# A change to a kernel

A Trainium2 kernel in raw Bass. Each change is traced through the code before it is run; then its result is given, and at the end why.

## The inputs

From the reference program:

~~~python
kernel_name = 'mk_gnn_preln_d2_gnn_r8_2d8234'
_drawn_inputs = setup_inputs
def setup_inputs(seed: int=0):
    np.random.seed(seed)
    _w = jnp.asarray
    def _rec_inputs():
        import jax
        import jax.numpy as jnp
        _gk = jax.random.key(seed)
        x = -8.776e-05 + 1 * jax.random.normal(jax.random.fold_in(_gk, 1), (6250, 512), jnp.float32)
        src = jax.random.randint(jax.random.fold_in(_gk, 2), (100000,), 0, 6250, jnp.int32)
        dst = jnp.minimum((6250 * jax.random.uniform(jax.random.fold_in(_gk, 3), (100000,)) ** 2.0).astype(jnp.int32), 49999)
        _o = jnp.argsort(dst, stable=True)
        src = src[_o]
        dst = dst[_o]
        return (x, src, dst)
    x, src, dst = _rec_inputs()
    def _L0_gnn_setup():
        import jax, jax.numpy as jnp
        import numpy as np
        N_NODES = 1250
        N_EDGES = 20000
        D_IN = 512
        D_OUT = 512
        key = jax.random.key(seed)
        k1, k2, k3 = jax.random.split(key, 3)
        x = jax.random.normal(k1, (N_NODES, D_IN), dtype=jnp.float32)
        W = jax.random.normal(k2, (D_IN, D_OUT), dtype=jnp.float32) * (1.0 / np.sqrt(D_IN))
        b = jnp.zeros((D_OUT,), dtype=jnp.float32)
        edge_index = jax.random.randint(k3, (2, N_EDGES), 0, N_NODES, dtype=jnp.int32)
        return {'x': x, 'W': W, 'b': b, 'edge_index': edge_index}
    _L0_gnn_all = _L0_gnn_setup()
    _L0_gnn_in = {k: v for k, v in _L0_gnn_all.items() if k in ('W', 'b')}
    del _L0_gnn_all
    def _L1_gnn_setup():
        import jax, jax.numpy as jnp
        import numpy as np
        LN_EPS = 1e-05
        key = jax.random.key(seed)
        k1, k2, k3, k4 = jax.random.split(key, 4)
        N, D, E = (1250, 512, 18750)
        scale = 1.0 / np.sqrt(D)
        return {'node_feature': jax.random.normal(k1, (N, D), dtype=jnp.float32), 'edge_index': jax.random.randint(k2, (2, E), 0, N, dtype=jnp.int64), 'ln_gamma': jnp.ones((D,), dtype=jnp.float32), 'ln_beta': jnp.zeros((D,), dtype=jnp.float32), 'w_l': jax.random.normal(k3, (D, D), dtype=jnp.float32) * scale, 'b_l': jnp.zeros((D,), dtype=jnp.float32), 'w_r': jax.random.normal(k4, (D, D), dtype=jnp.float32) * scale}
    _L1_gnn_all = _L1_gnn_setup()
    _L1_gnn_in = {k: v for k, v in _L1_gnn_all.items() if k in ('ln_gamma', 'ln_beta', 'w_l', 'b_l', 'w_r')}
    del _L1_gnn_all
    return {'x': x, 'src': src, 'dst': dst, 'L0_gnn_W': _L0_gnn_in['W'], 'L0_gnn_b': _L0_gnn_in['b'], 'L1_gnn_ln_gamma': _L1_gnn_in['ln_gamma'], 'L1_gnn_ln_beta': _L1_gnn_in['ln_beta'], 'L1_gnn_w_l': _L1_gnn_in['w_l'], 'L1_gnn_b_l': _L1_gnn_in['b_l'], 'L1_gnn_w_r': _L1_gnn_in['w_r']}
def setup_inputs(seed=0):
    import zlib
    import numpy as np
    out = dict(_drawn_inputs(seed))
    spreads = {'L0_gnn_b': (0.0, 0.1),
     'L1_gnn_ln_gamma': (1.0, 0.2),
     'L1_gnn_ln_beta': (0.0, 0.1),
     'L1_gnn_b_l': (0.0, 0.1)}
    factors = {}
    for name, (base, spread) in spreads.items():
        noise = np.random.default_rng([zlib.crc32(name.encode()), seed]).standard_normal(out[name].shape)
        drawn = base * np.exp(spread * noise) if base else spread * noise
        out[name] = jnp.asarray(drawn.astype(out[name].dtype))
    for name, factor in factors.items():
        out[name] = (out[name] * factor).astype(out[name].dtype)
    return out
~~~

## The kernel

This version passes the check below. Parts that the changes do not touch are left out, as marked.

~~~python
from contextlib import ExitStack
import concourse.bass as bass
from concourse import mybir
ALU = mybir.AluOpType
ACT = mybir.ActivationFunctionType
F32 = mybir.dt.float32
F16 = mybir.dt.float16
I32 = mybir.dt.int32
U32 = mybir.dt.uint32
P = 128
QUAD = 4
RING = 16
RQ = RING // QUAD
SQ = 8
EPS = 1e-5
UP = 2048.0
HIST_COLS = 40
X_GROUP = 7
def ds(start, size):
    return bass.ds(start, size)
def gnn_kernel(nc, x, src, dst, W0, b0, gamma, beta, w_l, b_l, w_r, out):
    N, D = x.shape
    E = src.shape[0]
    KC = D // P
    NT = (N + P - 1) // P
    LAST = N - (NT - 1) * P
    NB = (E + P - 1) // P
    FULLB = E // P
    BC = (NB + P - 1) // P
    NQ = (NB + QUAD - 1) // QUAD
    STEPS = NQ + NT - 1
    GROUPS = (NB + RING - 1) // RING
    HP = 125
# ... lines 34 to 40 stand in the diff
    with ExitStack() as ctx:
        def sb(name, shape, dt):
            return ctx.enter_context(nc.sbuf_tensor(name, shape, dt))
        def bank(name):
            return ctx.enter_context(nc.psum_tensor(name, [P, 512], F32))
        def sem(name):
            return ctx.enter_context(nc.semaphore(name))
        nodes = sb("nodes", [P, NT * D], F32)
        nodes16 = nodes[:, :].bitcast(F16)
        ring = sb("ring", [P, RING * 2 * D], F16)
        sel = sb("sel", [P, SQ * QUAD * P], F16)
        weights = sb("weights", [P, 3 * KC * D], F32)
        w0_sb, wl_sb, wr_sb = (weights[:, n * KC * D:(n + 1) * KC * D] for n in range(3))
        b0_sb = sb("b0_sb", [P, D], F32)
        Bl = sb("Bl", [P, D], F32)
        Br = sb("Br", [P, D], F32)
        work = sb("work", [P, 13 * D], F32)
# ... lines 58 to 70 stand in the diff
        iotaf = sb("iotaf", [P, P], F32)
        tile0 = sb("tile0", [P, NT], F32)
        thr = sb("thr", [P, 1], F32)
        ident = sb("ident", [P, P], F32)
        ident16 = sb("ident16", [P, P], F16)
        zero16 = sb("zero16", [P, 2], F16)
        iota_t = sb("iota_t", [P, P], F32)
        absd = sb("absd", [P, 2 * QUAD * P], F16)
        eps = sb("eps", [P, 1], F32)
        one_c = sb("one_c", [P, 1], F32)
        gcol = sb("gcol", [P, KC], F32)
        bcol = sb("bcol", [P, KC], F32)
        cnt = sb("cnt", [P, NT], F32)
        cols = sb("cols", [P, 12, NT], F32)
        deg, sdeg, dinv, sdx, rstd0, scale0, bias0, dinv_up, cinv_up, has, sum0, ssq0 = (cols[:, n, :] for n in range(12))
# ... lines 86 to 92 stand in the diff
        natf = weights[:, 0:2 * BC * P]
        d125 = work[:, 0:HC].bitcast(I32)
        dig_i = work[:, HC:3 * HC].bitcast(I32)
# ... lines 96 to 101 stand in the diff
        last_lane = work[:, 12 * D + 2 * P:12 * D + 3 * P]
        wnat = work[:, 4 * D:12 * D]
        nmean0 = bias0
        aggp = ctx.enter_context(nc.psum_tensor("aggp", [P, 2 * 512], F32))
        trp, outp, ztp, misc, misc2 = (bank(n) for n in ("trp", "outp", "ztp", "misc", "misc2"))
        outs = (outp, misc)
        ld_d125, ld_nat, ld_w, ld_small = (sem(n) for n in ("ld_d125", "ld_nat", "ld_w", "ld_small"))
        ld_x = [sem(f"ld_x{g}") for g in range(XG)]
        consts, natz, nat_cast, nat_tr, nat_cp = (sem(n) for n in ("consts", "natz", "nat_cast", "nat_tr", "nat_cp"))
        digits, oh_made, oh_used, hist, iota_ok = (sem(n) for n in ("digits", "oh_made", "oh_used", "hist", "iota_ok"))
        dchain, cnt_ok, deg_ok, sdeg_ok, mean_ok, var_ok, sdx_ok, scale_ok = (
            sem(n) for n in ("dchain", "cnt_ok", "deg_ok", "sdeg_ok", "mean_ok", "var_ok", "sdx_ok", "scale_ok"))
        bcast, be_ok, be_row, meta = (sem(n) for n in ("bcast", "be_ok", "be_row", "meta"))
        t_made, hi_made, hip_made, split0, t1_stored = (sem(n) for n in ("t_made", "hi_made", "hip_made", "split0", "t1_stored"))
        wl_ld, w_tr, w_cp, beta_made, bias_mm, w_done = (
            sem(n) for n in ("wl_ld", "w_tr", "w_cp", "beta_made", "bias_mm", "w_done"))
        got = [[sem(f"got{l}_{j}") for j in range(RING)] for l in range(2)]
        def two(name):
            return [sem(f"{name}{l}") for l in range(2)]
        idx_set, idx_read = two("idx_set"), two("idx_read")
        arrived, freed, s_free, s_ready, s_abs, s_iota = (
            two(n) for n in ("arrived", "freed", "s_free", "s_ready", "s_abs", "s_iota"))
        agg_done, agg_out, agg_tr, aggT_ok, mm_done, mm_read, tin_ld, tin_used, res_ok = (
            two(n) for n in ("agg_done", "agg_out", "agg_tr", "aggT_ok", "mm_done", "mm_read", "tin_ld", "tin_used", "res_ok"))
        v1_ok, sd1_ok, v2_ok, sd2_ok, z_ok, z_tr, zT_ok, split_ok, t2_stored, zT_stored = (
# ... lines 127 to 134 stand in the diff
            sp.wait_ge(natz, 2)
            whole = (BC - 1) * P
            for nat, e in ((natd, dst), (nats, src)):
                sp.dma_start(nat[:, 0:whole].rearrange("p (c l) -> p c l", l=P),
                             e[0:whole * P].rearrange("(c p l) -> p c l", p=P, l=P)).then_inc(ld_nat, 16)
                sp.dma_start(nat[0:FULLB - whole, whole:whole + P],
                             e[whole * P:FULLB * P].rearrange("(p l) -> p l", l=P)).then_inc(ld_nat, 16)
                sp.dma_start(nat[FULLB - whole:NB - whole, whole:whole + E - FULLB * P],
                             e[FULLB * P:E].rearrange("(p l) -> p l", p=1)).then_inc(ld_nat, 16)
            sp.dma_start(b0_sb[:, :], b0.rearrange("(a d) -> a d", a=1).broadcast_to((P, D))).then_inc(ld_small, 16)
            sp.dma_start(Br[:, :], b_l.rearrange("(a d) -> a d", a=1).broadcast_to((P, D))).then_inc(ld_small, 16)
            with nc.allow_non_contiguous_dma("512 numbers, once"):
                sp.dma_start(gcol[:, :], gamma.rearrange("(c p) -> p c", p=P)).then_inc(ld_small, 16)
                sp.dma_start(bcol[:, :], beta.rearrange("(c p) -> p c", p=P)).then_inc(ld_small, 16)
            for g in range(XG):
                t0 = g * X_GROUP
                n = X_GROUP if g < XG - 1 else X_GROUP - 1
                sp.dma_start(nodes[:, t0 * D:(t0 + n) * D].rearrange("p (t d) -> p t d", d=D),
                             x[t0 * P:(t0 + n) * P, :].rearrange("(t p) d -> p t d", p=P)).then_inc(ld_x[g], 16)
                if g == XG - 1:
                    sp.wait_ge(consts, 1)
                    sp.dma_start(nodes[0:LAST, (NT - 1) * D:NT * D], x[(NT - 1) * P:N, :]).then_inc(ld_x[g], 16)
            sp.wait_ge(hist, 1)
            sp.dma_start(w0_sb[:, :].rearrange("p (c n) -> p c n", n=D),
                         W0.rearrange("(c p) n -> p c n", p=P)).then_inc(ld_w, 16)
# ... lines 160 to 170 stand in the diff
                    for j in range(RING):
                        sp.wait_ge(got[l][j], g * 16 + 16)
                        if j % QUAD == QUAD - 1:
                            sp.sem_inc(arrived[l], 1)
        @block.gpsimd
        def _(pool):
            pool.iota(iotaf[:, :], [[1, P]], base=0, channel_multiplier=0,
                      allow_small_or_imprecise_dtypes=True).then_inc(iota_ok, 1)
            pool.memset(natd, -1).then_inc(natz, 1)
            pool.memset(nats, 0).then_inc(natz, 1)
            pool.memset(nodes[:, (NT - 1) * D:NT * D], 0.0).then_inc(consts, 1)
            for t, v in ((ident, 0.0), (ident16, 0.0), (zero16, 0.0), (onesf, 1.0), (last_lane, 1.0), (eps, EPS), (one_c, 1.0)):
                pool.memset(t[:, :], v).then_inc(consts, 1)
            pool.iota(tile0[:, :], [[P, NT]], base=0, channel_multiplier=0,
                      allow_small_or_imprecise_dtypes=True).then_inc(consts, 1)
            pool.iota(thr[:, :], [[0, 1]], base=P, channel_multiplier=P,
                      allow_small_or_imprecise_dtypes=True).then_inc(consts, 1)
            pool.wait_ge(consts, 10)
            for m in (ident, ident16):
                pool.affine_select(out=m[:, :], in_=m[:, :], compare_op=ALU.not_equal, fill=1.0,
# ... lines 191 to 203 stand in the diff
                    pool.wait_ge(arrived[0], NQ)
                    pool.wait_ge(s_free[0], STEPS + SQ)
                pool.sem_inc(freed[l], RQ)
                def gather_round(g, q):
                    for j in range(RING):
                        if j % QUAD == 0:
                            pool.wait_ge(freed[l], g * RQ + (j // QUAD + 1))
                            pool.sem_inc(passed, 1)
                        if j == 0:
                            pool.tensor_copy(idx[:, q * RING:(q + 1) * RING], srcT[:, ds(g * RING, RING)]).then_inc(idx_set[l], 1)
                            pool.wait_ge(idx_set[l], g + 1)
                            pool.sem_inc(passed, 1)
                        c = q * RING + j
                        pool.indirect_dma_start(
                            out=ring[:, j * 2 * D:(j + 1) * 2 * D], out_offset=None, in_=table[l],
                            in_offset=bass.IndirectOffsetOnAxis(ap=idx[:, c:c + 1], axis=0)).then_inc(got[l][j], 16)
                assert GROUPS % 2 == 1
                with pool.Fori(0, GROUPS - 1, 2) as g:
# ... lines 222 to 224 left out
        def live(T, back, count=NT):
            return not isinstance(T, int) or 0 <= T - back < count
        def tiles(eng, body, first, drain):
            for T in range(first):
                body(T, T % 2)
            assert NT % 2 == 1 and first % 2 == 0
            with eng.Fori(first, NT - 1, 2) as T:
                body(T, 0)
                body(T + 1, 1)
            for T in range(NT - 1, NT + drain):
                body(T, T % 2)
        @block.scalar
        def _(act):
            act.wait_ge(iota_ok, 1)
            nc.scalar.activation(iotax[:, NT * HIST_COLS:].rearrange("p (v c) -> p v c", c=HIST_COLS),
                                 iotaf[:, :].rearrange("p (v c) -> p v c", c=1).broadcast_to((P, P, HIST_COLS)),
                                 ACT.Copy).then_inc(digits, 1)
# ... lines 242 to 254 stand in the diff
                unused = passes[0] % 2 * 512
                if passes[0] >= 2:
                    act.wait_ge(var_ok, passes[0] - 1)
# ... lines 258 to 264 stand in the diff
                    summed(T, ACT.Copy, sum0)
                act.wait_ge(var_ok, passes[0])
                nc.scalar.activation(nmean0[:, t0:t0 + X_GROUP], sum0[:, t0:t0 + X_GROUP], ACT.Copy,
                                     scale=-1.0 / D).then_inc(mean_ok, 1)
                act.wait_ge(mean_ok, g + 1)
                for T in range(t0, t0 + X_GROUP):
                    summed(T, ACT.Square, ssq0, bias=nmean0[:, T:T + 1])
            act.wait_ge(var_ok, 2 * NT)
            nc.scalar.activation(sdx, ssq0, ACT.Sqrt, bias=eps[:, :], scale=1.0 / D).then_inc(sdx_ok, 1)
            act.wait_ge(deg_ok, 1)
# ... lines 275 to 290 stand in the diff
                hi = act.value_load(be_i[0:1, ds(T + 1, 1)], min_val=0, max_val=NQ - 1)
                nc.scalar.activation(iota_t[:, :], iotaf[:, :], ACT.Identity, bias=tile0[:, ds(T, 1)]).then_inc(s_iota[l], 1)
                act.wait_ge(s_iota[l], T + 1)
                with act.Fori(lo, hi + 1) as qd:
                    act.wait_ge(s_free[l], qd + T + 1)
                    o = ((qd + T) & 1) * (QUAD * P)
                    for j in range(QUAD):
                        ins = nc.scalar.activation(absd[:, ds(o + j * P, P)], iota_t[:, :], ACT.Abs,
                                                   bias=dstT[:, ds(qd * QUAD + j, 1)], scale=-1.0)
                    ins.then_inc(s_abs[l], 1)
                    act.wait_ge(s_abs[l], qd + T + 1)
# ... lines 302 to 337 stand in the diff
                    act.wait_ge(mm_done[1], T - 1)
                if live(T, 1):
                    act.wait_ge(tin_ld[1], T * 16)
                act.dma_start(xin[:, q * D:(q + 1) * D], xT_dram[ds(T * P, P), :]).then_inc(tin_ld[1], 16)
            def store_out(T, q):
                act.wait_ge(res_ok[1], T + 1)
                if live(T, 1):
                    act.wait_ge(out_stored, T * 16)
                rows = LAST if isinstance(T, int) and T == NT - 1 else P
                act.dma_start(out[ds(T * P, rows), :], res[0:rows, q * D:(q + 1) * D]).then_inc(out_stored, 16)
            def second_phase(T, q):
                if live(T, 2):
                    load_xT(T - 2, q)
                if live(T, 5):
                    store_out(T - 5, 1 - q)
# ... lines 353 to 359 stand in the diff
        @block.tensor
# ... lines 361 to 374 stand in the diff
                v = onehot[0:HP, o:o + OH].rearrange("p (v c) -> p v c", c=HIST_COLS)
                for c in range(HIST_COLS):
# ... lines 377 to 382 stand in the diff
            pe.matmul(misc[0:1, 0:NT], be_c[0:NT, :], ident[0:NT, 0:NT], start=True, stop=True,
                      skip_group_check=True).then_inc(be_row, 1)
            pe.wait_ge(ld_w, 16)
            pe.wait_ge(split0, NT)
            def turn_weights():
                pe.wait_ge(wl_ld, 32)
                for n in range(2):
                    for c in range(KC):
                        k = n * KC + c
                        if k >= 2:
                            pe.wait_ge(w_cp, k - 1)
                        for r in range(KC):
                            o = (n * KC + r) * D + c * P
                            mm = pe.transpose((ztp, outp)[k % 2][:, r * P:(r + 1) * P], wnat[:, o:o + P], ident[:, :])
# ... lines 397 to 399 left out
                for w, bk in ((wl_sb, misc), (wr_sb, misc2)):
                    for c in range(KC):
                        mm = pe.matmul(bk[:, :], beta_b[:, c * P:(c + 1) * P], w[:, c * D:(c + 1) * D],
                                       start=(c == 0), stop=(c == KC - 1))
                    mm.then_inc(bias_mm, 1)
            def gathered(l, T, q):
                a = aggp[:, q * 512:(q + 1) * 512]
                lo = pe.value_load(be_i[0:1, ds(T, 1)], min_val=0, max_val=NQ - 1)
                hi = pe.value_load(be_i[0:1, ds(T + 1, 1)], min_val=0, max_val=NQ - 1)
                if live(T, 2):
                    pe.wait_ge(agg_out[l], T - 1)
                def quad(qd, first):
                    pe.wait_ge(arrived[l], qd + 1)
                    pe.wait_ge(s_ready[l], qd + T + 1)
                    o = ((qd + T) & (SQ - 1)) * (QUAD * P)
                    r = (qd & (RQ - 1)) * (QUAD * 2 * D)
                    for j in range(QUAD):
                        s = sel[:, ds(o + j * P, P)]
                        mm = pe.matmul(a, s, ring[:, ds(r + j * 2 * D, D)], start=first and j == 0, stop=False,
# ... lines 419 to 421 left out
                        mm = pe.matmul(a, s, ring[:, ds(r + j * 2 * D + D, D)], start=False, stop=False,
# ... lines 423 to 425 left out
                with pe.If(lo < hi):
                    with pe.Fori(lo + 1, hi + 1) as qd:
                        quad(qd, False)
                if l == 0:
                    pe.matmul(a, ident16[:, :], nodes16[:, ds(T * 2 * D, D)], start=False, stop=False, skip_group_check=True)
                    mm = pe.matmul(a, ident16[:, :], nodes16[:, ds(T * 2 * D + D, D)], start=False, stop=True,
# ... lines 432 to 434 left out
                mm.then_inc(agg_done[l], 1)
            def turn_agg(l, T, q):
                pe.wait_ge(agg_out[l], T + 1)
                if live(T, 1):
                    pe.wait_ge(aggT_ok[l], T)
                for c in range(KC):
                    mm = pe.transpose(trp[:, c * P:(c + 1) * P], agg[:, q * D + c * P:q * D + (c + 1) * P], ident[:, :])
                mm.then_inc(agg_tr[l], 1)
            def project(l, T, q, w, more=None):
# ... lines 444 to 446 left out
                if live(T, 2):
                    pe.wait_ge(mm_read[l], T - 1)
                out2 = outs[q]
                for c in range(KC):
                    mm = pe.matmul(out2[:, :], aggT[:, c * P:(c + 1) * P], w[:, c * D:(c + 1) * D],
                                   start=(c == 0), stop=(c == KC - 1 and more is None))
                if more is not None:
                    pe.wait_ge(tin_ld[l], T * 16 + 16)
                    for c in range(KC):
                        mm = pe.matmul(out2[:, :], xin[:, q * D + c * P:q * D + (c + 1) * P], more[:, c * D:(c + 1) * D],
# ... lines 457 to 463 stand in the diff
                    mm = pe.transpose(ztp[:, c * P:(c + 1) * P], zs[:, c * P:(c + 1) * P], ident[:, :])
                mm.then_inc(z_tr, 1)
# ... lines 466 to 473 stand in the diff
                    turn_agg(0, T - 1, 1 - q)
            def second_phase(T, q):
                if live(T, 0):
                    gathered(1, T, q)
                if live(T, 2):
                    project(1, T - 2, q, wl_sb, wr_sb)
# ... lines 480 to 486 stand in the diff
        @block.vector
        def _(dve):
            v = nc.vector
            link_n = [0]
            def link(ins, sem_=dchain):
                link_n[0] += 1
                ins.then_inc(dchain, 1)
                dve.wait_ge(dchain, link_n[0])
# ... lines 495 to 500 left out
            v.tensor_scalar(dig_i[0:HP, 0:HC], d125[0:HP, :], 7, None, ALU.arith_shift_right).then_inc(digits, 1)
# ... lines 502 to 505 left out
            for k in range(CHUNKS):
# ... lines 507 to 509 left out
                for a, n, d0 in ((0, NT, 0), (NT, P, HC)):
                    ins = v.tensor_tensor(
                        onehot[0:HP, o + a * HIST_COLS:o + (a + n) * HIST_COLS].rearrange("p (v c) -> p v c", c=HIST_COLS),
                        dig[0:HP, d0 + k * HIST_COLS:d0 + (k + 1) * HIST_COLS].rearrange("p (a c) -> p a c", a=1).broadcast_to((HP, n, HIST_COLS)),
                        iotax[0:HP, a * HIST_COLS:(a + n) * HIST_COLS].rearrange("p (v c) -> p v c", c=HIST_COLS),
                        ALU.is_equal)
                ins.then_inc(oh_made, 1)
            dve.wait_ge(sdx_ok, 1)
            link(v.reciprocal(rstd0, sdx))
            link(v.tensor_scalar(rstd0, rstd0, UP, None, ALU.mult))
            dve.wait_ge(oh_used, CHUNKS)
# ... lines 521 to 527 stand in the diff
            v.tensor_scalar(deg, cnt[:, :], 1.0, None, ALU.add).then_inc(deg_ok, 1)
            dve.wait_ge(be_row, 1)
            v.tensor_copy(be_i[0:1, 1:NT + 1], misc[0:1, 0:NT]).then_inc(be_row, 1)
            dve.wait_ge(sdeg_ok, 1)
            link(v.reciprocal(dinv, sdeg))
            link(v.tensor_tensor(scale0, rstd0, dinv, ALU.mult))
            v.tensor_tensor(bias0, nmean0, scale0, ALU.mult).then_inc(scale_ok, 1)
            link(v.tensor_scalar(dinv_up, dinv, 1.0 / UP, None, ALU.mult))
            link(v.tensor_scalar(has, cnt[:, :], 1.0, None, ALU.min))
            link(v.tensor_scalar(cinv_up, cnt[:, :], 1.0, None, ALU.max))
            link(v.reciprocal(cinv_up, cinv_up))
# ... lines 539 to 561 stand in the diff
                for n, w in enumerate((wl_sb, wr_sb)):
                    for c in range(KC):
                        k = n * KC + c
                        dve.wait_ge(w_tr, k + 1)
                        v.tensor_copy(w[:, c * D:(c + 1) * D], (ztp, outp)[k % 2][:, :]).then_inc(w_cp, 1)
                dve.wait_ge(ld_small, 64)
                for c in range(KC):
                    v.tensor_scalar(beta_b[:, c * P:(c + 1) * P], onesf, bcol[:, c:c + 1], None,
                                    ALU.mult).then_inc(beta_made, 1)
                dve.wait_ge(bias_mm, 2)
                link(v.tensor_copy(Bl[:, :], misc[:, :]))
                link(v.tensor_tensor(Br[:, :], misc2[:, :], Br[:, :], ALU.add))
                for w, up in ((wl_sb, 1.0), (wr_sb, 1.0 / UP)):
                    for c in range(KC):
                        v.tensor_scalar(w[:, c * D:(c + 1) * D], w[:, c * D:(c + 1) * D], gcol[:, c:c + 1], up,
                                        ALU.mult, ALU.mult).then_inc(w_done, 1)
            def evacuate(l, T, q, by):
                dve.wait_ge(agg_done[l], T + 1)
                if live(T, 2):
                    dve.wait_ge(agg_tr[l], T - 1)
                v.tensor_scalar(agg[:, q * D:(q + 1) * D], aggp[:, q * 512:(q + 1) * 512], by[:, ds(T, 1)], None,
                                ALU.mult).then_inc(agg_out[l], 1)
            def copy_aggT(l, T):
                dve.wait_ge(agg_tr[l], T + 1)
# ... lines 586 to 646 stand in the diff
                dve.wait_ge(mm_done[1], T + 1)
                v.scalar_tensor_tensor(act_sum, Bl[:, :], has[:, ds(T, 1)], outs[q][:, :], ALU.mult, ALU.add).then_inc(mm_read[1], 1)
                dve.wait_ge(mm_read[1], T + 1)
                v.tensor_tensor(x1, act_sum, Br[:, :], ALU.add).then_inc(tin_used[1], 1)
                dve.wait_ge(tin_used[1], T + 1)
                if live(T, 2):
                    dve.wait_ge(out_stored, (T - 1) * 16)
                else:
                    dve.wait_ge(t2_stored, NT * 16)
                v.scalar_tensor_tensor(res[:, q * D:(q + 1) * D], x1, 0.0, nodes[:, ds(T * D, D)], ALU.max,
                                       ALU.add).then_inc(res_ok[1], 1)
            def second_phase(T, q):
                if live(T, 0):
                    evacuate(1, T, q, cinv_up)
                if live(T, 3):
                    result(T - 3, 1 - q)
                if live(T, 1):
                    copy_aggT(1, T - 1)
            copy_weights()
            tiles(dve, first_phase, 6, 4)
            tiles(dve, second_phase, 6, 3)
# ... lines 668 to 684 left out
~~~

## The check

Each version is built for the chip and then run in the instruction-level simulator with its race detector on. The run must end, and the outputs must be finite and agree with the reference within bounds. A version can fail by a data race, a semaphore race, a deadlock, NaN or inf, wrong values, a read of memory that it has not written, or a refusal by the build. The simulator fills memory that was never written with NaN and refuses most reads of bytes that still belong to an earlier tile.

## Change 1, to the kernel above

~~~diff
--- before.py
+++ after.py
@@ -34,7 +34,9 @@
     HC = E // HP
     CHUNKS = HC // HIST_COLS
     XG = NT // X_GROUP
+    T1_CUTS = [*range(0, NT - 5, 6), NT - 2, NT]
     DIG = NT + P
+    assert 2 * BC <= CHUNKS
     assert HP * HC == E and CHUNKS * HIST_COLS == HC and XG * X_GROUP == NT and D == 512
     table = [nc.dram_tensor(f"table{n}", [NT * P, 2 * D], F16, kind="Internal").ap() for n in range(2)]
     xT_dram = nc.dram_tensor("xT_dram", [NT * P, D], F32, kind="Internal").ap()
@@ -58,13 +60,13 @@
         def wk(n):
             return work[:, n * D:(n + 1) * D]
         agg = work[:, 0:2 * D]
-        aggT, act_sum, x1, g1, zs = wk(2), wk(3), wk(4), wk(5), wk(6)
+        aggT, act_sum, x1, zs = wk(2), wk(3), wk(4), wk(6)
+        g1 = work[:, 4 * D:6 * D]
         zT = work[:, 7 * D:9 * D]
         beta_b = act_sum
         stage = work[:, 9 * D:11 * D].bitcast(F16)
         res = work[:, 9 * D:11 * D]
         xin = work[:, 11 * D:13 * D]
-        t32 = work[:, 0:4 * D]
         dstT = sb("dstT", [P, NQ * QUAD], F32)
         srcT = sb("srcT", [P, NQ * QUAD], U32)
         idx = sb("idx", [P, 2 * RING], U32)
@@ -86,7 +88,7 @@
         be_c = sb("be_c", [P, 1], F32)
         be_i = sb("be_i", [1, NT + 1], I32)
         st = sb("st", [P, 12], F32)
-        mv = sb("mv", [P, 4], F32)
+        mv = sb("mv", [P, 8], F32)
         rs = sb("rs", [P, 12], F32)
         natd = sel[:, 0:2 * BC * P].bitcast(I32)
         nats = sel[:, 2 * BC * P:4 * BC * P].bitcast(I32)
@@ -96,6 +98,7 @@
         dig = work[:, 3 * HC:4 * HC].bitcast(F16)
         iotax = weights[:, KC * D:KC * D + DIG * HIST_COLS // 2].bitcast(F16)
         onehot = ring[:, :]
+        t32 = ring[:, :].bitcast(F32)
         OH = DIG * HIST_COLS
         hcnt = work[0:NT, 12 * D:12 * D + P]
         onesf = work[:, 12 * D + P:12 * D + 2 * P]
@@ -127,8 +130,10 @@
             sem(n) for n in ("v1_ok", "sd1_ok", "v2_ok", "sd2_ok", "z_ok", "z_tr", "zT_ok", "split_ok", "t2_stored", "zT_stored"))
         out_stored = sem("out_stored")
         passed, passed_v = sem("passed"), sem("passed_v")
-        vchain = sem("vchain")
+        va, vb = sem("va"), sem("vb")
         block = ctx.enter_context(nc.Block())
+        def t32_of(q):
+            return t32[:, q * D:(q + 1) * D]
         @block.sync
         def _(sp):
             sp.dma_start(d125[0:HP, :], dst.rearrange("(p c) -> p c", p=HP)).then_inc(ld_d125, 16)
@@ -160,11 +165,10 @@
             for n, w in enumerate((w_l, w_r)):
                 sp.dma_start(wnat[:, n * KC * D:(n + 1) * KC * D].rearrange("p (c n) -> p c n", n=D),
                              w.rearrange("(c p) n -> p c n", p=P)).then_inc(wl_ld, 16)
-            for g in range(XG):
-                sp.wait_ge(split0, X_GROUP * (g + 1))
-                t0 = g * X_GROUP
-                sp.dma_start(table[0][t0 * P:(t0 + X_GROUP) * P, :].rearrange("(t p) c -> p t c", p=P),
-                             nodes16[:, t0 * 2 * D:(t0 + X_GROUP) * 2 * D].rearrange("p (t c) -> p t c", c=2 * D)
+            for t0, t1 in zip(T1_CUTS, T1_CUTS[1:]):
+                sp.wait_ge(split0, t1)
+                sp.dma_start(table[0][t0 * P:t1 * P, :].rearrange("(t p) c -> p t c", p=P),
+                             nodes16[:, t0 * 2 * D:t1 * 2 * D].rearrange("p (t c) -> p t c", c=2 * D)
                              ).then_inc(t1_stored, 16)
             for l in range(2):
                 with sp.Fori(0, GROUPS) as g:
@@ -191,13 +195,14 @@
                                    base=0, pattern=[[-1, P]], channel_multiplier=1).then_inc(consts, 1)
             pool.affine_select(out=last_lane[:, :], in_=last_lane[:, :], compare_op=ALU.is_ge, fill=0.0,
                                base=-(P - 1), pattern=[[0, P]], channel_multiplier=1).then_inc(consts, 1)
-            with pool.Fori(0, NT // 4) as four:
-                T = four * 4 + 3
-                pool.wait_ge(t_made, T + 1)
-                pool.tensor_copy(nodes16[:, ds(T * 2 * D, D)], t32[:, 3 * D:4 * D]).then_inc(hip_made, 1)
+            with pool.Fori(0, NT // 8) as eight:
+                for h in range(2):
+                    T = eight * 8 + h * 4 + 3
+                    pool.wait_ge(t_made, T + 1)
+                    pool.tensor_copy(nodes16[:, ds(T * 2 * D, D)], t32_of(h * 4 + 3)).then_inc(hip_made, 1)
             for l in range(2):
                 if l == 0:
-                    pool.wait_ge(t1_stored, 16 * XG)
+                    pool.wait_ge(t1_stored, 16 * (len(T1_CUTS) - 1))
                     pool.wait_ge(meta, 2)
                 else:
                     pool.wait_ge(t2_stored, 16 * NT)
@@ -242,13 +247,12 @@
             act.wait_ge(ld_nat, 96)
             nc.scalar.activation(natf[:, 0:BC * P], natd, ACT.Copy).then_inc(nat_cast, 1)
             nc.scalar.activation(natf[:, BC * P:2 * BC * P], nats, ACT.Copy).then_inc(nat_cast, 1)
-            for k in range(2 * BC):
-                bk = (trp, ztp)[k % 2]
+            def copy_edges(k):
                 act.wait_ge(nat_tr, k + 1)
                 to = dstT if k < BC else srcT
                 b = (k % BC) * P
                 n = min(P, NQ * QUAD - b)
-                nc.scalar.activation(to[:, b:b + n], bk[:, 0:n], ACT.Copy).then_inc(nat_cp, 1)
+                nc.scalar.activation(to[:, b:b + n], (trp, ztp)[k % 2][:, 0:n], ACT.Copy).then_inc(nat_cp, 1)
             act.wait_ge(consts, 13)
             passes = [0]
             def summed(T, func, into, **more):
@@ -258,7 +262,11 @@
                 passes[0] += 1
                 nc.scalar.activation(aggp[:, unused:unused + D], nodes[:, T * D:(T + 1) * D], func,
                                      accum_out=into[:, T:T + 1], **more).then_inc(var_ok, 1)
+            assert XG >= BC
             for g in range(XG):
+                if g < BC:
+                    copy_edges(2 * g)
+                    copy_edges(2 * g + 1)
                 act.wait_ge(ld_x[g], 32 if g == XG - 1 else 16)
                 t0 = g * X_GROUP
                 for T in range(t0, t0 + X_GROUP):
@@ -275,16 +283,16 @@
             nc.scalar.activation(sdeg, deg, ACT.Sqrt).then_inc(sdeg_ok, 1)
             act.wait_ge(scale_ok, 1)
             def scaled(T, q):
-                if live(T, 4):
-                    act.wait_ge(split0, T - 3)
-                nc.scalar.activation(t32[:, q * D:(q + 1) * D], nodes[:, ds(T * D, D)], ACT.Relu,
+                if live(T, 8):
+                    act.wait_ge(split0, T - 7)
+                nc.scalar.activation(t32_of(q), nodes[:, ds(T * D, D)], ACT.Relu,
                                      bias=bias0[:, ds(T, 1)], scale=scale0[:, ds(T, 1)]).then_inc(t_made, 1)
-            assert NT % 4 == 1
-            for T in range(4):
+            assert NT % 8 == 1
+            for T in range(8):
                 scaled(T, T)
-            with act.Fori(1, NT // 4) as four:
-                for q in range(4):
-                    scaled(four * 4 + q, q)
+            with act.Fori(1, NT // 8) as eight:
+                for q in range(8):
+                    scaled(eight * 8 + q, q)
             scaled(NT - 1, 0)
             def selection(l, T):
                 lo = act.value_load(be_i[0:1, ds(T, 1)], min_val=0, max_val=NQ - 1)
@@ -302,36 +310,40 @@
                     nc.scalar.activation(sel[:, ds(((qd + T) & (SQ - 1)) * (QUAD * P), QUAD * P)],
                                          absd[:, ds(o, QUAD * P)], ACT.Relu,
                                          bias=one_c[:, :], scale=-1.0).then_inc(s_ready[l], 1)
-            def load_x(T, q):
-                if live(T, 2):
-                    act.wait_ge(tin_used[0], T - 1)
+            def load_x(T):
+                act.wait_ge(agg_done[0], T + 1)
                 if live(T, 1):
                     act.wait_ge(tin_ld[0], T * 16)
                 rows = LAST if isinstance(T, int) and T == NT - 1 else P
-                act.dma_start(xin[0:rows, q * D:(q + 1) * D], x[ds(T * P, rows), :]).then_inc(tin_ld[0], 16)
+                act.dma_start(nodes[0:rows, ds(T * D, D)], x[ds(T * P, rows), :]).then_inc(tin_ld[0], 16)
             def store_table(T, q):
                 act.wait_ge(split_ok, T + 1)
                 if live(T, 1):
                     act.wait_ge(t2_stored, T * 16)
                 act.dma_start(table[1][ds(T * P, P), :], stage[:, q * 2 * D:(q + 1) * 2 * D]).then_inc(t2_stored, 16)
+            def copy_zT(T, q):
+                act.wait_ge(z_tr, T + 1)
+                if live(T, 1):
+                    act.wait_ge(zT_stored, T * 16)
+                nc.scalar.activation(zT[:, q * D:(q + 1) * D], ztp[:, :], ACT.Copy).then_inc(zT_ok, 1)
             def store_zT(T, q):
                 act.wait_ge(zT_ok, T + 1)
-                if live(T, 1):
-                    act.wait_ge(zT_stored, T * 16)
                 act.dma_start(xT_dram[ds(T * P, P), :], zT[:, q * D:(q + 1) * D]).then_inc(zT_stored, 16)
             def first_phase(T, q):
-                if live(T, 3):
-                    load_x(T - 3, 1 - q)
-                if live(T, 5):
-                    store_table(T - 5, 1 - q)
+                if live(T, 7):
+                    copy_zT(T - 7, 1 - q)
+                if live(T, 2):
+                    load_x(T - 2)
                 if live(T, 6):
-                    store_zT(T - 6, q)
+                    store_table(T - 6, q)
+                if live(T, 7):
+                    store_zT(T - 7, 1 - q)
                 if live(T, 0):
                     selection(0, T)
             act.wait_ge(be_row, 2)
             act.wait_ge(split0, NT)
             act.sem_inc(s_free[0], SQ)
-            tiles(act, first_phase, 8, 6)
+            tiles(act, first_phase, 8, 7)
             act.wait_ge(zT_stored, 16 * NT)
             def load_xT(T, q):
                 if live(T, 2):
@@ -353,7 +365,6 @@
                 if live(T, 0):
                     selection(1, T)
             act.wait_ge(s_free[0], STEPS + SQ)
-            act.wait_ge(tin_used[0], NT)
             act.sem_inc(s_free[1], SQ)
             tiles(act, second_phase, 8, 5)
             act.wait_ge(out_stored, 16 * NT)
@@ -361,14 +372,6 @@
         def _(pe):
             pe.wait_ge(consts, 13)
             pe.wait_ge(nat_cast, 2)
-            for k in range(2 * BC):
-                bk = (trp, ztp)[k % 2]
-                if k >= 2:
-                    pe.wait_ge(nat_cp, k - 1)
-                pe.transpose(bk[:, 0:P], natf[:, k * P:(k + 1) * P], ident[:, :]).then_inc(nat_tr, 1)
-            pe.wait_ge(nat_cp, 2 * BC)
-            ends = dstT[:, 0:NQ * QUAD].rearrange("p (q j) -> p q j", j=QUAD)[:, 0:NQ - 1, QUAD - 1]
-            pe.matmul(outp[:, 0:NQ - 1], last_lane[:, :], ends, start=True, stop=True).then_inc(bcast, 1)
             for k in range(CHUNKS):
                 pe.wait_ge(oh_made, k + 1)
                 o = (k % 2) * OH
@@ -377,6 +380,13 @@
                     mm = pe.matmul(misc[0:NT, 0:P], v[:, 0:NT, c], v[:, NT:DIG, c],
                                    start=(k == 0 and c == 0), stop=(k == CHUNKS - 1 and c == HIST_COLS - 1))
                 mm.then_inc(oh_used, 1)
+                if k < 2 * BC:
+                    if k >= 2:
+                        pe.wait_ge(nat_cp, k - 1)
+                    pe.transpose((trp, ztp)[k % 2][:, 0:P], natf[:, k * P:(k + 1) * P], ident[:, :]).then_inc(nat_tr, 1)
+            pe.wait_ge(nat_cp, 2 * BC)
+            ends = dstT[:, 0:NQ * QUAD].rearrange("p (q j) -> p q j", j=QUAD)[:, 0:NQ - 1, QUAD - 1]
+            pe.matmul(outp[:, 0:NQ - 1], last_lane[:, :], ends, start=True, stop=True).then_inc(bcast, 1)
             pe.wait_ge(hist, 1)
             pe.transpose(misc2[:, 0:NT], hcnt, ident[0:NT, 0:NT]).then_inc(cnt_ok, 1)
             pe.wait_ge(be_ok, 1)
@@ -457,7 +467,7 @@
                                        start=False, stop=(c == KC - 1))
                 mm.then_inc(mm_done[l], 1)
             def turn_z(T):
-                pe.wait_ge(split_ok, T + 1)
+                pe.wait_ge(res_ok[0], T + 1)
                 if live(T, 1):
                     pe.wait_ge(zT_ok, T)
                 for c in range(KC):
@@ -466,8 +476,8 @@
             def first_phase(T, q):
                 if live(T, 0):
                     gathered(0, T, q)
-                if live(T, 4):
-                    turn_z(T - 4)
+                if live(T, 5):
+                    turn_z(T - 5)
                 if live(T, 2):
                     project(0, T - 2, q, w0_sb)
                 if live(T, 1):
@@ -480,7 +490,7 @@
                 if live(T, 1):
                     turn_agg(1, T - 1, 1 - q)
             turn_weights()
-            tiles(pe, first_phase, 6, 4)
+            tiles(pe, first_phase, 6, 5)
             pe.wait_ge(agg_out[0], NT)
             pe.wait_ge(w_done, 2 * KC)
             tiles(pe, second_phase, 6, 2)
@@ -521,7 +531,7 @@
             v.tensor_copy(hcnt, misc[0:NT, 0:P]).then_inc(hist, 1)
             dve.wait_ge(bcast, 1)
             dve.wait_ge(hist, 1)
-            v.tensor_scalar(t32[:, 0:NQ - 1], outp[:, 0:NQ - 1], thr[:, :], 0.0, ALU.is_lt, ALU.add,
+            v.tensor_scalar(agg[:, 0:NQ - 1], outp[:, 0:NQ - 1], thr[:, :], 0.0, ALU.is_lt, ALU.add,
                             accum_out=be_c[:, 0:1]).then_inc(be_ok, 1)
             dve.wait_ge(cnt_ok, 1)
             link(v.tensor_copy(cnt[:, :], misc2[:, 0:NT]))
@@ -539,23 +549,26 @@
             link(v.tensor_scalar(cinv_up, cinv_up, 1.0 / UP, None, ALU.mult))
             def high(T, q, highs):
                 dve.wait_ge(t_made, T + 1)
-                v.tensor_copy(nodes16[:, ds(T * 2 * D, D)], t32[:, q * D:(q + 1) * D]).then_inc(hi_made, 1)
+                v.tensor_copy(nodes16[:, ds(T * 2 * D, D)], t32_of(q)).then_inc(hi_made, 1)
             def low(T, q, highs):
-                if q < 3:
-                    dve.wait_ge(hi_made, highs + q + 1)
+                if q % 4 < 3:
+                    dve.wait_ge(hi_made, highs + q % 4 + 1)
                 else:
                     dve.wait_ge(hip_made, highs)
-                v.tensor_tensor(nodes16[:, ds(T * 2 * D + D, D)], t32[:, q * D:(q + 1) * D],
+                v.tensor_tensor(nodes16[:, ds(T * 2 * D + D, D)], t32_of(q),
                                 nodes16[:, ds(T * 2 * D, D)], ALU.subtract).then_inc(split0, 1)
-            with dve.Fori(0, NT // 4) as four:
-                T = four * 4
-                high(T, 0, four * 3)
-                high(T + 1, 1, four * 3)
-                low(T, 0, four * 3)
-                high(T + 2, 2, four * 3)
-                low(T + 1, 1, four * 3)
-                low(T + 2, 2, four * 3)
-                low(T + 3, 3, four + 1)
+            with dve.Fori(0, NT // 8) as eight:
+                for h in range(2):
+                    T = eight * 8 + h * 4
+                    q = h * 4
+                    before = eight * 6 + h * 3
+                    high(T, q, before)
+                    high(T + 1, q + 1, before)
+                    low(T, q, before)
+                    high(T + 2, q + 2, before)
+                    low(T + 1, q + 1, before)
+                    low(T + 2, q + 2, before)
+                    low(T + 3, q + 3, eight * 2 + h + 1)
             high(NT - 1, 0, NT // 4 * 3)
             low(NT - 1, 0, NT // 4 * 3)
             def copy_weights():
@@ -586,61 +599,93 @@
                 if live(T, 1):
                     dve.wait_ge(mm_done[l], T)
                 v.tensor_copy(aggT, trp[:, :]).then_inc(aggT_ok[l], 1)
-            def copy_zT(T, q):
-                dve.wait_ge(z_tr, T + 1)
-                if live(T, 2):
-                    dve.wait_ge(zT_stored, (T - 1) * 16)
-                v.tensor_copy(zT[:, q * D:(q + 1) * D], ztp[:, :]).then_inc(zT_ok, 1)
             y, v2, t2, u2 = (rs[:, 2 * n:2 * n + 2] for n in range(4))
             NEWTON = 3
-            def norms(T, q):
-                n = [0]
-                def then(ins):
-                    n[0] += 1
-                    ins.then_inc(v0, 1)
-                    dve.wait_ge(v0, T * LINKS + n[0])
-                dve.wait_ge(mm_done[0], T + 1)
-                v.tensor_tensor(act_sum, outs[q][:, :], b0_sb[:, :], ALU.add).then_inc(mm_read[0], 1)
-                dve.wait_ge(mm_read[0], T + 1)
-                dve.wait_ge(tin_ld[0], T * 16 + 16)
-                v.scalar_tensor_tensor(x1, act_sum, 0.0, xin[:, q * D:(q + 1) * D], ALU.max, ALU.add).then_inc(tin_used[0], 1)
-                dve.wait_ge(tin_used[0], T + 1)
-                then(v.bn_stats(st[:, 0:6], x1))
-                dve.sem_inc(passed_v, 1)
-                then(v.bn_aggr(mv[:, 0:2], st[:, 0:6]))
-                then(v.tensor_scalar(g1, x1, mv[:, 0:1], mv[:, 0:1], ALU.max, ALU.subtract))
-                then(v.bn_stats(st[:, 6:12], g1))
-                dve.sem_inc(passed_v, 1)
-                then(v.bn_aggr(mv[:, 2:4], st[:, 6:12]))
-                then(v.tensor_scalar(v2[:, 0:1], mv[:, 1:2], EPS, None, ALU.add))
-                then(v.scalar_tensor_tensor(v2[:, 1:2], v2[:, 0:1], EPS, mv[:, 3:4], ALU.mult, ALU.add))
-                then(v.tensor_scalar(t2.bitcast(I32), v2.bitcast(I32), 1, None, ALU.arith_shift_right))
-                then(v.tensor_scalar(y.bitcast(I32), t2.bitcast(I32), -1.0, float(0x5F3759DF), ALU.mult, ALU.add))
-                for _ in range(NEWTON):
-                    then(v.scalar_tensor_tensor(t2, y, -0.5, v2, ALU.mult, ALU.mult))
-                    then(v.tensor_tensor(u2, t2, y, ALU.mult))
-                    then(v.scalar_tensor_tensor(y, u2, 1.5, y, ALU.add, ALU.mult))
-                then(v.tensor_scalar(u2[:, 1:2], y[:, 1:2], UP, None, ALU.mult))
-                v.tensor_scalar(zs, g1, mv[:, 2:3], u2[:, 1:2], ALU.subtract, ALU.mult).then_inc(v0, 1)
-                n[0] += 1
-                v.scalar_tensor_tensor(nodes[:, ds(T * D, D)], g1, y[:, 0:1], x1, ALU.mult, ALU.add).then_inc(res_ok[0], 1)
-                if live(T, 2):
-                    dve.wait_ge(t2_stored, (T - 1) * 16)
-                dve.wait_ge(v0, T * LINKS + n[0])
-                s = q * 2 * D
-                then(v.tensor_copy(stage[:, s:s + D], zs))
-                v.tensor_tensor(stage[:, s + D:s + 2 * D], zs, stage[:, s:s + D], ALU.subtract).then_inc(split_ok, 1)
-                dve.wait_ge(split_ok, T + 1)
-                assert n[0] == LINKS
-            LINKS = 12 + 3 * NEWTON
-            v0 = sem("v0")
+            A_STEPS, B_STEPS = 6, 16
+            def norms(a, b, qa):
+                na, nb = [0], [0]
+                def a_done(ins):
+                    na[0] += 1
+                    ins.then_inc(va, 1)
+                def b_done(ins):
+                    nb[0] += 1
+                    ins.then_inc(vb, 1)
+                def a_before():
+                    dve.wait_ge(va, a * A_STEPS + na[0])
+                def b_before():
+                    dve.wait_ge(vb, b * B_STEPS + nb[0])
+                ma, mb = 4 * qa, 4 * (1 - qa)
+                ga, gb = g1[:, qa * D:(qa + 1) * D], g1[:, (1 - qa) * D:(2 - qa) * D]
+                sb_ = (1 - qa) * 2 * D
+                xa = None if a is None else nodes[:, ds(a * D, D)]
+                xb = None if b is None else nodes[:, ds(b * D, D)]
+                if a is not None:
+                    dve.wait_ge(mm_done[0], a + 1)
+                    v.tensor_tensor(act_sum, outs[qa][:, :], b0_sb[:, :], ALU.add).then_inc(mm_read[0], 1)
+                if b is not None:
+                    b_done(v.tensor_scalar(v2[:, 0:1], mv[:, mb + 1:mb + 2], EPS, None, ALU.add))
+                if a is not None:
+                    dve.wait_ge(mm_read[0], a + 1)
+                    dve.wait_ge(tin_ld[0], a * 16 + 16)
+                    a_done(v.scalar_tensor_tensor(xa, act_sum, 0.0, xa, ALU.max, ALU.add))
+                if b is not None:
+                    b_before()
+                    b_done(v.scalar_tensor_tensor(v2[:, 1:2], v2[:, 0:1], EPS, mv[:, mb + 3:mb + 4], ALU.mult, ALU.add))
+                if a is not None:
+                    a_before()
+                    dve.sem_inc(passed_v, 1)
+                    a_done(v.bn_stats(st[:, 0:6], xa))
+                if b is not None:
+                    b_before()
+                    b_done(v.tensor_scalar(t2.bitcast(I32), v2.bitcast(I32), 1, None, ALU.arith_shift_right))
+                if a is not None:
+                    a_before()
+                    dve.sem_inc(passed_v, 1)
+                    a_done(v.bn_aggr(mv[:, ma:ma + 2], st[:, 0:6]))
+                if b is not None:
+                    b_before()
+                    b_done(v.tensor_scalar(y.bitcast(I32), t2.bitcast(I32), -1.0, float(0x5F3759DF), ALU.mult, ALU.add))
+                if a is not None:
+                    a_before()
+                    a_done(v.tensor_scalar(ga, xa, mv[:, ma:ma + 1], mv[:, ma:ma + 1], ALU.max, ALU.subtract))
+                for n in range(NEWTON):
+                    if b is not None:
+                        b_before()
+                        b_done(v.scalar_tensor_tensor(t2, y, -0.5, v2, ALU.mult, ALU.mult))
+                    if n == 0 and a is not None:
+                        a_before()
+                        a_done(v.bn_stats(st[:, 6:12], ga))
+                    if b is not None:
+                        b_before()
+                        b_done(v.tensor_tensor(u2, t2, y, ALU.mult))
+                    if n == 0 and a is not None:
+                        a_before()
+                        dve.sem_inc(passed_v, 1)
+                        a_done(v.bn_aggr(mv[:, ma + 2:ma + 4], st[:, 6:12]))
+                    if b is not None:
+                        b_before()
+                        b_done(v.scalar_tensor_tensor(y, u2, 1.5, y, ALU.add, ALU.mult))
+                if b is not None:
+                    b_before()
+                    b_done(v.tensor_scalar(u2[:, 1:2], y[:, 1:2], UP, None, ALU.mult))
+                    b_before()
+                    if live(b, 1):
+                        dve.wait_ge(z_tr, b)
+                    b_done(v.tensor_scalar(zs, gb, mv[:, mb + 2:mb + 3], u2[:, 1:2], ALU.subtract, ALU.mult))
+                    v.scalar_tensor_tensor(xb, gb, y[:, 0:1], xb, ALU.mult, ALU.add).then_inc(res_ok[0], 1)
+                    if live(b, 2):
+                        dve.wait_ge(t2_stored, (b - 1) * 16)
+                    b_before()
+                    b_done(v.tensor_copy(stage[:, sb_:sb_ + D], zs))
+                    b_before()
+                    v.tensor_tensor(stage[:, sb_ + D:sb_ + 2 * D], zs, stage[:, sb_:sb_ + D],
+                                    ALU.subtract).then_inc(split_ok, 1)
+                assert na[0] in (0, A_STEPS) and nb[0] in (0, B_STEPS)
             def first_phase(T, q):
                 if live(T, 0):
                     evacuate(0, T, q, dinv_up)
-                if live(T, 4):
-                    copy_zT(T - 4, q)
-                if live(T, 3):
-                    norms(T - 3, 1 - q)
+                if live(T, 3) or live(T, 4):
+                    norms(T - 3 if live(T, 3) else None, T - 4 if live(T, 4) else None, 1 - q)
                 if live(T, 1):
                     copy_aggT(0, T - 1)
             def result(T, q):
~~~

### Trace

1. The diff in order.
 - Constants: `T1_CUTS`, and an assertion `2 * BC <= CHUNKS`.
 - Views: `g1` grows to two slots at `work[4D:6D]`, whose slot 0 is `x1 = wk(4)`. `mv` goes to 8 columns. `t32` moves from `work[0:4D]` to `ring` read as F32, with eight slots through `t32_of`.
 - Semaphores: `va`, `vb` come, `vchain` and `v0` go.
 - SP: table-0 stores are cut by `T1_CUTS`.
 - Pool: the split loop goes by eight, and the wait becomes `16 * (len(T1_CUTS) - 1)`.
 - ACT: `copy_edges` is interleaved with the statistics. `scaled` has eight slots. `load_x` now writes `nodes`. `copy_zT` arrives on ACT. `tin_used[0]` waits go.
 - PE: edge transposes move inside the histogram loop. `turn_z` waits on `res_ok[0]`, one trip later.
 - DVE: the `be_c` scratch is `agg`, the split loop goes by eight, `copy_zT` leaves, and `norms(a, b, qa)` interleaves two tiles.

2. Numbers: N=6250, NT=49, LAST=106, NB=782, BC=7, NQ=196, CHUNKS=20, XG=7. The assertions hold: 14 <= 20, 49 % 8 = 1, 7 >= 7. `T1_CUTS` is 0,6,...,42,47,49, which is nine stores. Pool waits for 144 = 9*16, and every tile is covered once.

3. Does `t32` in `ring` collide with `onehot`? `onehot` uses f16 columns 0..14160 and `t32` uses 0..8192. The first `t32` write follows `act.wait_ge(scale_ok, 1)`. DVE increments that after `dve.wait_ge(oh_used, CHUNKS)`, so the histogram reads are done. At the other end, gathers into `ring` follow `t1_stored` at 144, whose last store waited for `split0` at 49. Each `low` waits for `hi_made` or `hip_made`, so the copies are covered too. No collision.

4. Slots of `scaled`: T=8 waits for `split0` at 1, so tile 0's `low` is finished. T=48, slot 0, waits for 41, so tile 40 is finished. `low` runs in tile order. Counts on DVE: `before = eight*6 + h*3`. At eight=5, h=1 this is 33, with waits for 34, 35, 36. The tail waits for 37 after 36+1 highs. Pool makes 12 `hip_made`; the last wait is 5*2+1+1 = 12. All match.

5. Can PE, ACT and DVE deadlock over the interleaved edge transposes? PE k=2 waits for `nat_cp` 1, which ACT gives at g=0. k=4 waits for 3, which needs ACT at g=1, after group 0's sums. Those need `ld_x[0]`, which SP issues before its `hist` wait. ACT at g needs `nat_tr` 2g+2, so chunks up to 2g+1. DVE makes all 20 chunks before `dve.wait_ge(sdx_ok, 1)`. No cycle. Banks: the histogram accumulates in `misc` while transposes use `trp` and `ztp`, so a transpose's flag clear does not reach `misc`.

6. `natf` lies in `weights[0:1792]`, which the `W0` load overwrites after `hist`. Transpose 13 now has no direct wait before that. Is it ordered? Chunk 19's matmul follows it on PE and carries `oh_used` 20, which gates `hist`. The Trainium skill's TensorE page states that matmuls complete in program order, so the read is finished. `bcast` waits for `nat_cp` 14 before reading `dstT`.

7. `load_x` overwrites `nodes` tile T as F32. Who still reads those bytes? The self-loop matmuls read `nodes16` tile T; `agg_done[0]` at T+1 is on the last. The table-0 store read them as well: `t1_stored`, Pool, gather, `got`, `arrived`, PE, `agg_done` form an unbroken chain. The split writers are behind `split0`. In tile 48 only 106 rows are loaded. The others hold the split of a zeroed row: mean 0, bias 0, Relu gives 0, and high and low are 0, so the F32 view is 0. Finite, and those rows are not stored to `out`.

8. `norms` parity. b=T-4 uses `mb`, `gb` and `sb_` of the other parity; `mb` and `gb` are where it wrote as a one trip before. `store_table(T-6, q)` and `copy_zT(T-7, 1-q)` agree. First trip T=3: a=0, b None. Last T=52: a None, b=48. Counts: A has 6; B has 2+2+9+1+1+1 = 16. Both match the constants.

9. Does b read statistics not yet complete? `mv[mb+3]` comes from the previous trip's final `bn_aggr`, with no later `va` wait before the read. At T=4, that `bn_aggr` of tile 0 is followed by `act_sum`, and `dve.wait_ge(mm_read[0], a + 1)` waits for this later DVE instruction before the read. The VectorE page warns that adjacent ops without a wait can read stale data, but a semaphore or an intervening op removes it; both are present. At T=52, tile 48's `bn_aggr` was followed by waited B steps of tile 47. `mv[mb+1]` was already waited for before `ga`. Every RAW inside A and B has its `a_before` or `b_before`, except `act_sum` into `xa`, which has the `mm_read[0]` wait.

10. `turn_z` waits for `res_ok`, not for the `vb` of `zs`. Is `zs` complete? The `xb` instruction follows `zs` on DVE and carries `res_ok`. The two-part `onehot` write with one `oh_made` on the last instruction rests on the same in-order engine; ACT/DVE queues are strict FIFO, and the DRAIN empties the pipe before a next op starts unless unheld. `zs` and `xb` are both on DVE, and the later one finishes later. The reverse direction has `dve.wait_ge(z_tr, b)` before the `zs` rewrite.

11. ACT's `copy_zT`: the first write to `zT` (formerly `wnat`) follows `z_tr`, which PE posts after `turn_weights`. Slot reuse waits for `zT_stored` at T*16, so one store is in flight and its count is unambiguous. PE waits for `zT_ok` at T before rewriting `ztp`. `tin_ld[0]` is serialised in the same way.

12. Cycle test at a middle trip T=20. PE `turn_z(15)` needs `res_ok` 16 (DVE trip 19) and `zT_ok` 15 (ACT trip 21's `copy_zT(14)`). ACT trip 21 first needs selection of tile 20, which PE has already consumed in `gathered(20)`, and `z_tr` 15 from PE trip 19. So this is satisfied without PE going further. DVE trip 19, b=15, needs `z_tr` 15 (PE trip 19) and `t2_stored` 14*16, `store_table(13)` at ACT trip 19. ACT trip 19's `load_x(17)` needs `agg_done` 18, and is met. ACT trip 21's `load_x(19)` needs `gathered(19)`, done. DVE trip 20 needs `z_tr` 16, given by PE trip 20 as above. No cycle.

13. Drains: PE T=53 turns z 48; ACT T=54 stores table 48, T=55 copies and stores zT 48. All totals reach 49. Phase two writes `xin`, which phase one no longer uses; `onesf` and `last_lane` readers are behind `bias_mm` and `agg_done`. `x1` shares `g1` slot 0 only after DVE's own phase one.

14. The riskiest new access is the in-place `load_x` into `nodes`, closed by `act.wait_ge(agg_done[0], T + 1)` and the chain of step 7. Next is `zs` behind `res_ok`, resting on DVE order. No fault was found; the forecast is a pass, with residual doubt about unprinted lines and register-offset `bn_stats`.

Verdict before the run: it passes the check (chance of passing: 83 in 100).

### Result

The version passed the check.

## Why change 1 passed

A near version failed with a data race:

~~~text
RaceCondition: Single-core race (core 0)
WRITE(work) without proper synchronization with prior op WRITE(work) which is DVE instruction #50, but this WRITE is only synchronized with DVE instructions through #49. The current op is SDMA packets on HWDGE queue of SP (qSPDynamicHW) engines 0,1,2,3,4,5,6,7,8,9,10,11,12,13,14,15 (#21 on engine 0).
[cut]
~~~

From that version to this one:

~~~diff
--- before.py
+++ after.py
@@ -532,5 +532,5 @@
             dve.wait_ge(bcast, 1)
             dve.wait_ge(hist, 1)
-            v.tensor_scalar(xin[:, 0:NQ - 1], outp[:, 0:NQ - 1], thr[:, :], 0.0, ALU.is_lt, ALU.add,
+            v.tensor_scalar(agg[:, 0:NQ - 1], outp[:, 0:NQ - 1], thr[:, :], 0.0, ALU.is_lt, ALU.add,
                             accum_out=be_c[:, 0:1]).then_inc(be_ok, 1)
             dve.wait_ge(cnt_ok, 1)
~~~

The easiest place to break is the scratch output of the comparison that fills `be_c`. Only `accum_out` is wanted, but the full result still writes NQ - 1 = 195 columns. Moving `t32` to `ring` meant choosing a new home for it.

SP waits only for `hist` before it issues the weight loads. `hist` is incremented by the `hcnt` copy, and the comparison comes after that copy on DVE. Nothing printed orders the loads behind the comparison, so the scratch must stay out of `wnat = work[:, 4 * D:12 * D]`, columns 2048 to 6143. `agg[:, 0:NQ - 1]` is columns 0 to 194, the same bytes the old `t32` used, and that placement protected the passing kernel.

The near version wrote `xin[:, 0:NQ - 1]`, columns 5632 to 5826. These lie inside the second load, `w_r` into columns 4096 to 6143. Its message says an SP DMA write to `work` is ordered only through DVE #49, while the earlier write is DVE #50. Likely #49 is the `hcnt` copy, #50 the comparison and the DMA the `w_r` load; the message names none of them. The rule, from the message, is that two writes to the same bytes need an ordering. A late scratch write would damage `w_r` (not run).

On a chip. No chip run of this version is shown, and a pass in the simulator leaves that open.

The trace in hindsight. The forecast was right, but the trace never tested the place where the near version broke. Step 1 lists "The `be_c` scratch is `agg`" and no later step compares it with `wnat` or the `hist` wait.

Steps 2, 4, 8, 12 and 13 recount correctly: nine stores, waits 34 to 37, 6 and 16 increments, last drain trips 53 and 55.

Step 10 rested on inference: the VectorE page says the DRAIN is not a data-visibility fence, so "the later one finishes later" is not a page's statement. The run shows that the checker accepts `res_ok` as covering `zs`. It also settles step 14's doubt about `bn_stats` at register offsets for build and simulator.

To carry over. When a view used as throwaway output is moved, compare the new columns with every DMA destination in the same buffer, and check whether each DMA's wait covers that instruction or only the one before it.
